# A change to a kernel

A Trainium2 kernel in raw Bass. Each change is traced through the code before it is run; then its result is given, and at the end why.

## The inputs

From the reference program:

~~~python
kernel_name = 'mk_seq_preln_d1_jaxref_r4_1d669d'
~~~

The reference program's inputs, by name, type and shape:

~~~text
L0_attn_x: float32 [8, 1024, 256]
L0_attn_ln_g: float32 [256]
L0_attn_ln_b: float32 [256]
L0_attn_W_in: float32 [256, 1024]
L0_attn_conv_w: float32 [512, 1, 4]
L0_attn_conv_b: float32 [512]
L0_attn_W_xproj: float32 [512, 96]
L0_attn_W_dt: float32 [64, 512]
L0_attn_b_dt: float32 [512]
L0_attn_A_log: float32 [512, 16]
L0_attn_D_param: float32 [512]
L0_attn_W_out: float32 [512, 256]
L0_ffn_Wg: float32 [256, 8]
L0_ffn_bg: float32 [8]
L0_ffn_W1: float32 [8, 256, 512]
L0_ffn_b1: float32 [8, 512]
L0_ffn_W2: float32 [8, 512, 256]
L0_ffn_b2: float32 [8, 256]
L0_ffn_gamma: float32 [256]
L0_ffn_beta: float32 [256]
~~~

## The kernel

This version passes the check below. Parts that the changes do not touch are left out, as marked.

~~~python
from contextlib import ExitStack
import concourse.bass as bass
from concourse import mybir
P = 128
CH = 512
NT = CH // P
EPS = 1e-5
ALU = mybir.AluOpType
ACT = mybir.ActivationFunctionType
AX = mybir.AxisListType
F32 = mybir.dt.float32
I32 = mybir.dt.int32
# ... lines 13 to 19 stand in the diff
            eng.wait_ge(sem, per * c + k)
    else:
        eng.wait_ge(sem, c * per + k)
def wait_apart(eng, passed, waits):
    for sem, per, c, k in waits:
        wait(eng, sem, per, c, k)
        if not isinstance(c, int):
            eng.sem_inc(passed, 1)
def mamba_moe_kernel(nc, x, ln_g, ln_b, W_in, conv_w, conv_b, W_xproj, W_dt, b_dt, A_log, D_param, W_out,
                     Wg, bg, W1, b1, W2, b2, gamma, beta, out):
    B, L, D = x.shape
    DI = W_in.shape[1] // 2
    G = DI // P
    KD = D // P
    N = A_log.shape[1]
    R = W_dt.shape[0]
    TAPS = conv_w.shape[2]
    HALO = TAPS - 1
    NC = B * L // CH
    assert L == 2 * CH and NC % 2 == 0 and NT == 4 and G == 4 and KD == 2 and R + 2 * N == 96
    E = Wg.shape[1]
    T = NC * NT
    xf = x.rearrange("b l d -> (b l) d")
    x_t = xf.rearrange("(c i p) d -> c p i d", p=P, i=NT)
    x1_dram = nc.dram_tensor("x1_scratch", (B * L, D), F32, kind="Internal").ap()
    x1_t = x1_dram.rearrange("(c i p) d -> c p i d", p=P, i=NT)
    b_dram = nc.dram_tensor("b_scratch", (2, 2 * N, CH), F32, kind="Internal").ap()
    xs_dram = nc.dram_tensor("xs_scratch", (E * xs_region(T) + (E - 1) * P, D + 2), F32, kind="Internal").ap()
    F = W1.shape[2]
    KF = F // P
    with ExitStack() as ctx:
        NTT = 2 * T + E - 1
        ident = ctx.enter_context(nc.sbuf_tensor("ident", [P, P], F32))
        turned_h = ctx.enter_context(nc.sbuf_tensor("turned_h", [P, KD * CH], F32))
        tabi = ctx.enter_context(nc.sbuf_tensor("tile_table", [P, 2, NTT], I32))
        landed = turned_h[:, 0:NTT + 1]
        changed = turned_h[:, NTT + 1:2 * NTT + 1]
        aside = turned_h[:, 2 * NTT + 1:2 * NTT + 1 + RING]
        order = turned_h[:, 3 * NTT + 1:4 * NTT + 1].bitcast(I32)
# ... lines 59 to 66 left out
        assert E * KF * D == N * CH
        w2 = rows_c[:]
        experts = []
        for h in range(2):
            half = slice(h * E // 2, (h + 1) * E // 2)
            experts.append((w2.rearrange("p (e k d) -> p e k d", e=E, k=KF)[:, half],
                            W2[half].rearrange("e (k p) d -> p e k d", p=P)))
        w1_all = ctx.enter_context(nc.sbuf_tensor("w1_all", [P, KD * 2 * DI + (N - 4) * CH], F32))
        win_flat = w1_all[:, 0:KD * 2 * DI]
        b_rows = w1_all[:, KD * 2 * DI:]
        delta = ctx.enter_context(nc.sbuf_tensor("delta", [P, G * CH], F32))
        drive_u = ctx.enter_context(nc.sbuf_tensor("drive_u", [P, 2 * CH], F32))
        assert E * D == G * CH and E * KD * F == KD * 2 * DI + (N - 4) * CH and 2 * KD * F == KD * 2 * DI
        w1_t = W1.rearrange("e (p k) f -> p e (k f)", k=KD)
# ... lines 81 to 91 left out
        mamba_block(nc, x_t, x1_t, b_dram, ln_g, ln_b, W_in, conv_w, conv_b, W_xproj, W_dt, b_dt, A_log, D_param,
                    W_out, Wg, bg, xs_dram, ident, turned_h, tabi, landed, changed, aside, tab_e, tab_r, aside_done, scat, order, order_done, acc_dram, rows_c, experts, w_in,
                    win_flat, b_rows, delta, drive_u, expert_rows, w1_parts, w1_in, NC, D, DI, G, KD, N, R, TAPS, HALO)
        moe_block(nc, x1_dram, out.rearrange("b l d -> (b l) d").rearrange("(c i p) d -> c p i d", p=P, i=NT),
                  xs_dram, ident, tabi, aside, tab_e, tab_r, aside_done, scat, order, order_done, acc_dram,
                  w1_all, w1_in, w2, w_in, b1r, b1_in, b2b, gm, bt, small_in, NC, D, KD, E, F)
def early_tiles(nt, experts):
    return CUTS[0] * 2 * nt - experts + 1
def xs_region(tiles):
    return (tiles + 1) * P
def mamba_block(nc, x_t, x1_t, b_dram, ln_g, ln_b, W_in, conv_w, conv_b, W_xproj, W_dt, b_dt, A_log, D_param,
                W_out, Wg, bg, xs_dram, ident, turned_h, tabi, landed, changed, aside, tab_e, tab_r, aside_done, scat, order, order_done, acc_dram, rows_c, experts, w_ready,
                win_flat, b_rows, delta, drive_u, expert_rows, w1_parts, w1_in, NC, D, DI, G, KD, N, R,
# ... lines 105 to 116 left out
    T = NC * NT
    REG = xs_region(T)
    XW = D + 2
    NTT = 2 * T + E - 1
    NE = early_tiles(NT, E)
    NK = len(CUTS) + 1
    NSEG = NK * E
    PADS = E + NTT - 2 * T
# ... lines 125 to 130 left out
    with ExitStack() as ctx:
        def sb(name, shape, dt=F32):
            return ctx.enter_context(nc.sbuf_tensor(name, shape, dt))
        def sem(name):
            return ctx.enter_context(nc.semaphore(name))
        win = win_flat.rearrange("p (k n) -> p k n", k=KD)
# ... lines 137 to 143 left out
        lng = sb("lng", [P, KD])
        lnb = sb("lnb", [P, KD])
# ... lines 146 to 150 left out
        mv = sb("mv", [P, NT, 2])
        eps = sb("eps", [P, 2])
        nm = sb("nm", [P, 2, NT])
# ... lines 154 to 156 left out
        nb = sb("nb", [P, 3, 2, NT])
        sc = sb("sc", [P, 3, NT])
        hT = turned_h[:].rearrange("p (k n) -> p k n", k=KD)
# ... lines 160 to 191 left out
        wg = sb("wg", [P, KD, E])
# ... lines 193 to 198 left out
        rT = xb[:].rearrange("p i d -> p (i d)").rearrange("p (k n) -> p k n", k=KD)
# ... lines 200 to 205 left out
        seen = sb("seen", [P, E])
# ... lines 207 to 259 left out
        meta = sem("row_meta_done")
# ... lines 261 to 312 left out
        EARLY_AT = [CUTS[0] * SG + at for at in (47, 48, 50, 51)] + [(CUTS[0] + 1) * SG + at for at in range(46, 54)] + [
            c * SG + 47 for c in CUTS[1:]]
# ... lines 315 to 321 left out
        def due(at, offset, d, span=SG):
            c, rest = divmod(at - offset, span)
# ... lines 324 to 326 left out
        def there(kind, g, d, c, only):
            if only is not None:
                return c == only
            return (kind, g, d) not in [u[:3] for at, special in ((0, START), (NC - 1, END)) if c == at
                                        for u in special]
        table = [(kind, g, 0, -1, 1, 0) for kind, g in FIRST]
        for c in range(NC + 2):
            table += [(kind, g, c + d, c * SG + at, parts, lag) for kind, g, d, at, parts, lag, only in uses
                      if 0 <= c + d < NC and there(kind, g, d, c, only)]
        for u, v in zip(table[len(FIRST):], table[len(FIRST) + 1:]):
            assert u[3] + u[4] <= v[3] + v[4], (u, v)
# ... lines 338 to 388 left out
        def early_table(q):
            return proj("rank", 0, q)[0:1, 64:64 + 2 * P].rearrange("p (k t) -> p k t", k=2)[:, :, 0:NE]
# ... lines 391 to 394 left out
        def _(sync):
# ... lines 396 to 420 left out
            def load_b(q, m):
# ... lines 422 to 425 left out
                row = 2 * brow(m)
                sync.dma_start(bb[:, row:row + 2, :], b_dram[q % 2, 2 * m:2 * m + 2, :].partition_broadcast(P)
# ... lines 428 to 449 left out
            ):
                with nc.allow_non_contiguous_dma(reason="small weights"):
# ... lines 452 to 495 left out
            for j in range(E, PADS):
                r = E * REG + (j - E) * P
                sync.dma_start(xs_dram[r:r + P, :], pad).then_inc(pad_out, 16)
# ... lines 499 to 503 left out
            for e in range(E // 2):
                end_row = sync.value_load(padi[0:1, e:e + 1], min_val=0, max_val=E * REG - P)
                sync.dma_start(xs_dram[bass.ds(end_row, P), :], pad).then_inc(pad_out, 16)
# ... lines 507 to 510 left out
        def _(dve):
# ... lines 512 to 520 left out
            def stats_b(q):
# ... lines 522 to 524 left out
                for i in range(NT):
                    ins = dve.bn_aggr(mv[:, i, :], st[:, i, :])
                ins.then_inc(ln_step, 1)
            def route_step(q, j):
# ... lines 529 to 539 left out
                elif j in (2, 8):
                    ins = dve.tensor_tensor_scan(cn[:].rearrange(flat), first[:].rearrange(flat),
                                                 equals(q).rearrange(flat), 0.0, ALU.mult, ALU.add)
                elif j in (3, 9):
                    ins = dve.scalar_tensor_tensor(sel[:, j // 9], cn[:], 1.0, equals(q), ALU.is_equal, ALU.mult)
                elif j == 4:
                    ins = dve.scalar_tensor_tensor(lg[:], sel[:, 0], -3e38, logits(q), ALU.mult, ALU.add)
# ... lines 547 to 550 left out
                elif j == 7:
                    dve.wait_ge(meta, 2 * q)
                    ins = dve.tensor_tensor(ex[:], second(q), mx[:], ALU.subtract)
                elif j == 10:
                    dve.wait_ge(proj_full, full("rank", 0, q))
                    ins = dve.tensor_tensor(pick[:], sel[:], ranks(q).unsqueeze(1).broadcast_to([P, 2, NT, E]),
                                            ALU.mult)
                elif j == 11:
                    dve.wait_ge(scat, 16 * 2 * NT * q)
                    with nc.allow_low_precision(reason="one term of the sum is not zero, a row number"):
                        ins = dve.tensor_reduce(sli[:], pick[:], AX.X, ALU.add)
                else:
                    if q == CUTS[0]:
                        dve.wait_ge(tab_e, 4)
                        dve.tensor_tensor_scan(first_end[:, 1:], ones[:, 0:E], full_tiles(q), 0.0, ALU.mult, ALU.add
                                               ).then_inc(tab_e, 1)
                    if q == CUTS[0] + 1:
                        dve.tensor_copy(tabi[0:1, :, 0:NE], early_table(q)).then_inc(tab_e, 1)
# ... lines 569 to 572 left out
            def early_step(j):
                if j == 0:
                    dve.wait_ge(*routed(CUTS[0] - 1, 13))
# ... lines 576 to 583 left out
                elif j == 4:
                    dve.wait_ge(tab_e, 5)
                    ins = dve.tensor_scalar(first_end[:, 1:], first_end[:, 1:], float(NE), None, ALU.min)
# ... lines 587 to 591 left out
                elif j == 7:
                    dve.wait_ge(tab_e, 7)
                    ins = dve.tensor_scalar(first_jump[:], had[:, 0], float(-P), float(REG), ALU.mult, ALU.add)
# ... lines 595 to 597 left out
                elif j == 9:
                    dve.wait_ge(tab_e, 9)
                    ins = dve.tensor_tensor(first_jump[:], first_passed[:], first_jump[:], ALU.mult)
# ... lines 601 to 606 left out
                else:
                    dve.wait_ge(*routed(CUTS[j - 11] - 1, 13))
                    ins = count_tiles(j - 10, base)
                ins.then_inc(tab_e, 1)
            def first_conv(g):
                dve.wait_ge(*emptied("x", g, 0))
                dst = xslot(0, g)
                dve.tensor_scalar(dst, xin[:, g, 0:CH], cw[:, g, 0:1], cb[:, g:g + 1], ALU.mult, ALU.add
                                  ).then_inc(conv_step, 1)
                for k in range(1, TAPS):
                    dve.wait_ge(conv_step, TAPS * g + k)
                    dve.scalar_tensor_tensor(dst, xin[:, g, k:k + CH], cw[:, g, k:k + 1], dst, ALU.mult, ALU.add
# ... lines 619 to 623 left out
            def scan(c, g, n):
# ... lines 625 to 647 left out
                dve.tensor_tensor_scan(dst, decay, drive, init, ALU.mult, ALU.add).then_inc(scan_done, 1)
            def weigh(t, j):
# ... lines 650 to 657 left out
                dve.tensor_tensor(wd[:, s % NWD], states(k, 2), cc[:, n:n + 2, :], ALU.mult
                                  ).then_inc(wd_done, 1)
            def gate(t):
# ... lines 661 to 665 left out
                dve.tensor_tensor(z, ps_y[:], z, ALU.mult).then_inc(gated, 1)
            def last_stats():
# ... lines 668 to 673 left out
                for i in range(NT):
                    dve.wait_ge(last_step, i + 1)
                    dve.bn_aggr(mv[:, i, :], st[:, i, :]).then_inc(last_step, 1)
            def last_rows():
# ... lines 678 to 683 left out
                for i in range(2, NT):
                    ins = dve.tensor_scalar(stage[:, i, 0:D], hx[:, i, :], x_ln[:, 0, i:i + 1], x_ln[:, 1, i:i + 1],
                                            ALU.mult, ALU.add)
# ... lines 687 to 700 left out
            for g in range(G):
                for k in range(TAPS):
                    dve.tensor_scalar(taps[:, g, k, :], ident[:], cw[:, g, k:k + 1], None, ALU.mult)
                ins = dve.tensor_scalar(skipd[:, g, :], ident[:], dp[:, g:g + 1], None, ALU.mult)
# ... lines 705 to 711 left out
            for i in range(NT):
                ins = dve.tensor_scalar(hx[:, i, :], xb[:, i, :], rr[:, 1, 0, i:i + 1], nb[:, 1, 0, i:i + 1],
                                        ALU.mult, ALU.add)
            ins.then_inc(norm_done, 1)
            dve.wait_ge(a_exp, 1)
            dve.tensor_scalar(a_neg[:], a_neg[:], -1.0, None, ALU.mult).then_inc(const_done, 1)
            for g in range(2):
                add_dt(0, g)
            for at in range(STEPS):
# ... lines 721 to 735 left out
                for offset, g in ADD_DT:
                    q = due(at, offset, 1)
                    if q is not None:
                        add_dt(q, g)
                for j, offset in enumerate(STATS):
                    q = due(at, offset, 2)
                    if q is not None:
                        (stats_a, stats_b)[j](q)
                for j, offset in enumerate(ROUTE):
                    q = due(at, offset, -1)
# ... lines 746 to 749 left out
            count = [0]
            def link(ins):
                count[0] += 1
                ins.then_inc(tab_r, 1)
                dve.wait_ge(tab_r, count[0])
# ... lines 755 to 764 left out
            dve.tensor_tensor(changed[0:1, 0:NE - 1], tabi[0:1, 1, 1:NE], tabi[0:1, 1, 0:NE - 1], ALU.not_equal
                              ).then_inc(order_done, 1)
            dve.wait_ge(order_done, 1)
            dve.scalar_tensor_tensor(order[0:1, 0:NE - 1], changed[0:1, 0:NE - 1], 16.0, landed[0:1, 0:NE - 1], ALU.mult,
# ... lines 769 to 774 left out
            link(dve.tensor_tensor_scan(ends[:, 1:], ones[:, 0:NSEG], size, 0.0, ALU.mult, ALU.add))
            link(dve.tensor_tensor(ahead, earlier, ends[:, 0:NSEG], ALU.subtract))
            link(dve.scalar_tensor_tensor(begins[:, 0:NSEG].rearrange("p (k e) -> p k e", e=E),
                                          ahead.rearrange("p (k e) -> p k e", e=E), float(P),
                                          base[:].unsqueeze(1).broadcast_to([P, NK, E]), ALU.mult, ALU.add))
            link(dve.tensor_scalar(begins[:, NSEG:], ends[:, NSEG:], float(-P), float(E * REG), ALU.mult, ALU.add))
            link(dve.tensor_tensor(jump, begins[:, 1:], begins[:, 0:NSEG], ALU.subtract))
            link(dve.tensor_scalar(passed_by, ends[:, 1:], idf[:, 0, 0:1], None, ALU.is_le))
            link(dve.tensor_tensor(jump, passed_by, jump, ALU.mult))
# ... lines 784 to 786 left out
            link(dve.tensor_tensor(next_e, passed_by, next_e, ALU.mult))
            link(dve.tensor_reduce(tile_at[:, 1:2], next_e, AX.X, ALU.add))
            dve.wait_ge(rows_turned, 1)
            link(dve.tensor_copy(tabi[0:1, :, NE:], ps_y[0:1, 2:4, 0:NTT - NE]))
            dve.tensor_tensor(changed[0:1, NE:NTT - 1], tabi[0:1, 1, NE + 1:], tabi[0:1, 1, NE:NTT - 1], ALU.not_equal
                              ).then_inc(order_done, 1)
            dve.wait_ge(order_done, 3)
            dve.scalar_tensor_tensor(order[0:1, NE:NTT - 1], changed[0:1, NE:NTT - 1], 16.0, landed[0:1, NE:NTT - 1],
                                     ALU.mult, ALU.add).then_inc(order_done, 1)
        @block.gpsimd
        def _(pool):
# ... lines 798 to 807 left out
            def factors(q):
                pool.wait_ge(rs_done, 3 * q + 2)
                pool.tensor_tensor(nb[:, q % 3], rr[:, q % 3], nm[:, 0, :].unsqueeze(1).broadcast_to([P, 2, NT]),
                                   ALU.mult).then_inc(prm, 1)
            def factors_x1(q):
                pool.wait_ge(rsr_done, 2 * q + 2)
                pool.tensor_tensor(x_ln[:, 1, :], x_ln[:, 0, :], nm[:, 1, :], ALU.mult).then_inc(prm1, 1)
            def scatter(q, k, i):
                if i == 0:
                    pool.wait_ge(*routed(q, 11))
                    pool.wait_ge(meta, 2 * q + k + 1)
                if (q, k, i) == (NC - 1, 0, 0):
                    pool.wait_ge(xn_dve, 1)
                pool.indirect_dma_start(
                    out=xs_dram, out_offset=bass.IndirectOffsetOnAxis(ap=sli[:, k, i:i + 1], axis=0),
                    in_=rows_from(q, k)[:, i, :], in_offset=None).then_inc(scat, 16)
            def times_u(t):
# ... lines 825 to 831 left out
                pool.tensor_tensor(du[:, g % 2, :], dl[:, g, :], xslot(q, g), ALU.mult).then_inc(du_done, 1)
            def times_b(t, m):
                c, g = t // G, t % G
                k = t * HB + m
                row = 2 * brow(m)
# ... lines 837 to 842 left out
                pool.tensor_tensor(dbu[:, k % NBU], du[:, g % 2, :].unsqueeze(1).broadcast_to([P, 2, CH]),
                                   bb[:, row:row + 2, :], ALU.mult).then_inc(dbu_done, 1)
            def weigh(t, j):
                c, g = t // G, t % G
                n = STAGED[j]
                rows = slice(n, n + 4, 3)
                s = 3 * t + j
                pool.wait_ge(scan_done, t * N + n + 4)
                if c % 2 == 0:
                    pool.tensor_copy(carry[:, g, rows], ss[:, s % 2, :, CH - 1]).then_inc(carry_pool, 1)
# ... lines 853 to 857 left out
                pool.tensor_tensor(wp[:, s % 2], ss[:, s % 2], cc[:, rows, :], ALU.mult
# ... lines 859 to 862 left out
            for at in range(STEPS // 2):
# ... lines 864 to 870 left out
                if at == NC * G * HB + 3:
                    pool.iota(landed, pattern=[[16, (NTT + 3) // 4], [0, 4]], base=0, channel_multiplier=0,
                              allow_small_or_imprecise_dtypes=True).then_inc(counts_made, 1)
                    pool.iota(aside, pattern=[[P, RING]], base=T * P, channel_multiplier=1,
# ... lines 875 to 883 left out
                for offset, k, i in SCATTER:
                    q = due(at, offset, -1, G * HB)
# ... lines 886 to 888 left out
        def _(act):
            def set_halo(q):
# ... lines 891 to 896 left out
                else:
                    act.copy(xin[:, :, 0:HALO], xin[:, :, CH:CH + HALO]).then_inc(halo, 1)
            def inv_std(q, step):
                r = q % 3
                if step == 0:
# ... lines 902 to 904 left out
                    act.mul(nm[:, 0, :], mv[:, :, 0], -1.0)
                    act.activation(pw[:, 0, :], mv[:, :, 1], ACT.Ln, bias=eps[:, 0:1], scale=1.0 + EPS)
                    act.activation(pw[:, 1, :], mv[:, :, 1], ACT.Ln, bias=eps[:, 1:2]).then_inc(rs_done, 1)
# ... lines 908 to 915 left out
            def stats_x1(q, step):
                if q == NC - 1:
                    return
                if step == 0:
# ... lines 920 to 923 left out
                    act.mul(nm[:, 1, :], sums[:], -1.0 / D).then_inc(lnr_step, 1)
                else:
# ... lines 926 to 933 left out
                    for i in range(NT):
                        ins = act.activation(junk[:, i, 0:D], hx[:, i, :], ACT.Square, bias=nm[:, 1, i:i + 1],
                                             accum_out=sqs[:, i:i + 1])
                    ins.then_inc(lnr_step, 1)
            def inv_std_x1(q, step):
# ... lines 939 to 941 left out
                elif step == 0:
                    act.wait_ge(last_step, 2 * NT)
                    act.wait_ge(prm1, q)
                    act.mul(nm[:, 1, :], mv[:, :, 0], -1.0)
                    act.activation(pw1[:], mv[:, :, 1], ACT.Ln, bias=eps[:, 1:2]).then_inc(rsr_done, 1)
# ... lines 947 to 951 left out
            def normalise(q, tiles):
# ... lines 953 to 959 left out
                for i in tiles:
                    ins = act.activation(hx[:, i, :], xb[:, i, :], ACT.Identity, bias=nb[:, r, 0, i:i + 1],
# ... lines 962 to 975 left out
            def row_meta(q, k):
# ... lines 977 to 980 left out
                rows = rows_from(q, k)
                if k == 0:
                    act.copy(stage[:, :, D], wt[:])
                else:
                    for i in range(NT):
                        act.mul(rows[:, i, D:D + 1], ex[:, i:i + 1], wt[:, i:i + 1])
                act.copy(rows[:, :, D + 1], idf[:, 0, q * NT:(q + 1) * NT]).then_inc(meta, 1)
            def weight_exp(q, step):
# ... lines 989 to 994 left out
                else:
                    act.wait_ge(e_done, 3 * q + 2)
                    if q > 0:
                        act.wait_ge(meta, 2 * q)
                    act.activation(wt[:], den[:], ACT.Exp, scale=-1.0).then_inc(e_done, 1)
            def residual_base(q):
# ... lines 1001 to 1003 left out
                for i in range(NT):
                    ins = act.activation(hx[:, i, :], hx[:, i, :], ACT.Identity, bias=nb[:, r, 1, i:i + 1],
                                         scale=sc[:, r, i:i + 1])
                ins.then_inc(xl_done, 1)
            def empty(kind, g, q):
# ... lines 1009 to 1013 left out
                elif kind == "x":
                    if g == 0:
                        act.wait_ge(halo, q + 1)
                    act.copy(xin[:, g, HALO:], src).then_inc(taken, 1)
                elif kind == "z":
                    if g == 0 and q >= 2:
                        act.wait_ge(proj_full, full("out", 1, q - 2))
                    act.copy(zt[:, q % 2, g, :], src).then_inc(taken, 1)
# ... lines 1022 to 1027 left out
                elif kind == "dbc":
# ... lines 1029 to 1031 left out
                    act.copy(dbc[0:R + 2 * N, :], src[0:R + 2 * N, :]).then_inc(taken, 1)
                elif kind == "turnx":
# ... lines 1034 to 1037 left out
                    act.copy(rT[:, g, :], src).then_inc(taken, 1)
# ... lines 1039 to 1042 left out
                elif kind == "turnu":
                    act.wait_ge(tb_done, 2 * NTP * (q * G + g))
                    act.copy(duT[:].rearrange("p i d -> p (i d)"), src).then_inc(taken, 1)
                elif kind == "bturn":
                    act.wait_ge(dg_done, NTP * q)
                    rows = src[:, 0:NT * 2 * N].rearrange("p (i n) -> p i n", i=NT)
                    for p, b in enumerate(BMS):
                        ins = act.copy(bT[:, :, p, :], rows[:, :, 2 * b:2 * b + 2])
                    ins.then_inc(taken, 1)
                elif kind == "out" and q == NC - 1:
                    act.copy(hx[:, 2 * g:2 * g + 2, :], src.rearrange("p (i d) -> p i d", i=2)).then_inc(taken, 1)
# ... lines 1054 to 1058 left out
                else:
                    act.copy(zt[:, q % 2, :, g * P:(g + 1) * P], src.rearrange("p (i d) -> p i d", i=NT)
# ... lines 1061 to 1110 left out
            def keep(k):
                t, n = k // N, k % N
                act.wait_ge(*released(k))
                act.copy(carry[:, t % G, n:n + 2], states(k, 2)[:, :, CH - 1]).then_inc(carry_act, 1)
# ... lines 1115 to 1128 left out
            for dst, src in ((lng[:], ln_g.rearrange("(k p) -> p k", p=P)), (lnb[:], ln_b.rearrange("(k p) -> p k", p=P))):
                with nc.allow_non_contiguous_dma(reason="small weights"):
                    act.dma_start(dst, src).then_inc(w_first, 16)
            for dst, src in ((cw[:], conv_w.rearrange("(g p) o k -> p g (o k)", p=P)),
                             (dp[:], D_param.rearrange("(g p) -> p g", p=P)),
                             (cb[:], conv_b.rearrange("(g p) -> p g", p=P))):
                with nc.allow_non_contiguous_dma(reason="small weights"):
# ... lines 1136 to 1176 left out
            for at in range(STEPS):
# ... lines 1178 to 1202 left out
                for j, offset in enumerate(INV_STD):
                    q = due(at, offset, 2)
                    if q is not None:
                        inv_std(q, j)
                for j, offset in enumerate(STATS_X1):
                    q = due(at, offset, -1)
                    if q is not None:
                        stats_x1(q, j)
                for j, offset in enumerate(INV_STD_X1):
                    q = due(at, offset, -1)
# ... lines 1213 to 1218 left out
                for j, offset in enumerate(EXP_W):
                    q = due(at, offset, -1)
                    if q is not None:
                        weight_exp(q, j)
                for j, offset in enumerate(START_DIAGONALS):
                    if at == offset:
                        diagonals(0, 2 + j)
                for j, offset in enumerate(DIAGONALS):
                    q = due(at, offset, 1)
                    if q:
                        diagonals(q, j)
                for k, offset in enumerate((IDS_0, IDS_1 if at < NC * SG else IDS_0)):
                    q = due(at, offset, -1)
# ... lines 1232 to 1239 left out
            for e in range(E // 2, E):
                end_row = act.value_load(padi[0:1, e:e + 1], min_val=0, max_val=E * REG - P)
                act.dma_start(xs_dram[bass.ds(end_row, P), :], pad).then_inc(pad_out, 16)
        @block.tensor
        def _(pe):
# ... lines 1245 to 1247 left out
            def project(kind, g, q, part, parts):
# ... lines 1249 to 1259 left out
                elif kind == "x":
# ... lines 1261 to 1263 left out
                    for k in range(KD * part // parts, KD * (part + 1) // parts):
                        ins = pe.matmul(dst, win[:, k, g * P:(g + 1) * P], hT[:, k, :],
                                        start=(k == 0), stop=(k == KD - 1))
                elif kind == "z":
                    for k in range(KD * part // parts, KD * (part + 1) // parts):
                        ins = pe.matmul(dst, hT[:, k, g * P:(g + 1) * P], win[:, k, DI:2 * DI],
                                        start=(k == 0), stop=(k == KD - 1))
# ... lines 1271 to 1294 left out
                elif kind == "logit":
                    for k in range(KD):
# ... lines 1297 to 1299 left out
                    for i in range(NT):
                        for k in range(KD):
                            ins = pe.matmul(dst[:, i * E:(i + 1) * E], rT[:, k, i * P:(i + 1) * P], wg[:, k, :],
                                            start=False, stop=(k == KD - 1), skip_group_check=True)
                elif kind == "rank":
# ... lines 1305 to 1309 left out
                    if q == CUTS[0]:
                        pe.wait_ge(tab_e, 4)
                        pe.matmul(dst[:, 64:64 + E], ones[:], over[:, 0], start=False, stop=False, skip_group_check=True)
                    if q == CUTS[0] + 1:
# ... lines 1314 to 1431 left out
            for at in range(STEPS):
# ... lines 1433 to 1439 left out
                for kind, g, d, offset, parts, _, only in uses:
                    for part in range(parts):
                        q = due(at, offset + part, d)
                        if q is not None and there(kind, g, d, q - d, only):
                            project(kind, g, q, part, parts)
            pe.wait_ge(tab_r, 1)
            pe.wait_ge(gated, NC * G)
            pe.matmul(ps_y[:, 1, 0:NSEG], ones[:], over[:, 1:].rearrange("p k e -> p (k e)"), start=True, stop=True
                      ).then_inc(counts_summed, 1)
            pe.wait_ge(tab_r, 14)
            for k in range(2):
                ins = pe.matmul(ps_y[0:1, 2 + k, :], tile_at[:, k:k + 1], ident[:], start=(k == 0), stop=(k == 1),
                                skip_group_check=True)
            ins.then_inc(rows_turned, 1)
def rows_of(t, c):
    return t[c] if isinstance(c, int) else t[bass.ds(c, 1)].rearrange("c p i d -> (c p) i d")
def wait_slot(eng, sem, t, ring, slot, per=16, more=0):
    if isinstance(t, int):
        v = per * (t // ring + 1 + more)
        if v > 0:
            eng.wait_ge(sem, v)
    else:
        wait(eng, sem, per // ring, t, per * (1 + more) - per // ring * slot)
def moe_block(nc, x1_dram, out_t, xs_dram, ident, tabi, aside, tab_e, tab_r, aside_done, scat, order, order_done, acc_dram,
              w1, w1_in, w2, w_in, b1r, b1_in, b2b, gm, bt, small_in, NC, D, KD, E, F):
    KF = F // P
    T = NC * NT
    NTT = 2 * T + E - 1
    NE = early_tiles(NT, E)
# ... lines 1469 to 1475 stand in the diff
    W = CT * D
    PIECES = T // CT
    SLOTS = 4
    LOADS = 8
# ... lines 1480 to 1488 stand in the diff
        def sem(name):
            return ctx.enter_context(nc.semaphore(name))
        b1t = sb("b1_turned", [P, E * KF])
        eps = sb("r_eps", [P, 1])
        x1 = sb("r_x1", [P, T * D])
        ee = sb("ee", [P, LOADS, W])
        yn = sb("yn", [P, 4, W])
# ... lines 1496 to 1505 stand in the diff
        w1s = sb("w1_tile", [P, 2, KD, F])
        hT = sb("e_hT", [P, 2, KF, P])
        ot = sb("ot", [P, 2, D])
        ow = sb("ow", [P, RING, D])
        ps_h = ctx.enter_context(nc.psum_tensor("e_ps_h", [P, 2, 2, CH], F32))
        ps_o = ctx.enter_context(nc.psum_tensor("e_ps_o", [P, 2, CH], F32))
        ps_b = ctx.enter_context(nc.psum_tensor("e_ps_b", [P, 2, CH], F32))
        passed = sem("e_passed")
        b1_done = sem("b1_turned")
        b1_copied = sem("b1_copied")
# ... lines 1516 to 1521 stand in the diff
        h_act = sem("h_done_on_scalar")
        o_full = sem("o_full")
        o_done = sem("o_done")
        o_weighed = sem("o_weighed")
        idx_done = sem("idx_done")
        t_out = [sem(f"tile_stored{i}") for i in range(RING)]
        x1_in = sem("c_x1_loaded")
        x1_up = sem("x1_slices_ready")
# ... lines 1530 to 1536 stand in the diff
        done = sem("c_done")
        o_out = sem("out_stored")
        block = ctx.enter_context(nc.Block())
        def tiles(eng, body, extra, rest):
            for s in range(PEEL):
                body(s, s % RING)
            with eng.Fori(0, TURNS) as i:
                for r in range(PEEL, PEEL + RING):
                    body(i * RING + r, r % RING)
                extra(i)
            eng.wait_ge(tab_r, 15)
            for s in range(NE, NTT + LAG):
# ... lines 1549 to 1555 stand in the diff
        def pieces_at(s):
            return [c for c in range(LAST_PIECE) if PIECE_AT[c] == s] if isinstance(s, int) else []
        def real(t):
            return not isinstance(t, int) or 0 <= t < NTT
        def inner(par, j):
            return ps_h[:, par, j // 2, j % 2 * P:j % 2 * P + P]
        def there(c):
            return 0 <= c < PIECES
        def piece(c):
            return x1[:, c * W:(c + 1) * W]
        def rows_of(t, c):
            n = NT // CT
            return t[c // n][:, c % n * CT:c % n * CT + CT, :]
        def batch(c):
            return next(j for j, (first, count) in enumerate(BATCHES) if first <= c < first + count)
        def ends_batch(c):
            return there(c) and sum(BATCHES[batch(c)]) == c + 1
        def part(i):
            return x1[:, bass.ds(i * W, W)].rearrange("p (j d) -> p j d", d=D)
        @block.sync
        def _(sync):
            def load_tile(t, slot):
                if real(t):
# ... lines 1579 to 1591 stand in the diff
                if there(c):
                    k = next(k for k in range(len(CUTS) + 1) if k == len(CUTS) or c < CUTS[k] * NT // CT)
                    if c == (CUTS[k - 1] * NT // CT if k else 0):
                        for slot in range(RING):
                            sync.wait_ge(t_out[slot], 16 * len(range(slot, BEFORE[k], RING)))
                    b = c % LOADS
                    if c >= LOADS:
                        sync.wait_ge(scaled, c - LOADS + 1)
                    sync.dma_start(ee[:, b].rearrange("p (i d) -> p i d", i=CT), rows_of(acc_t, c)).then_inc(c_in[b], 16)
            sync.wait_ge(tab_e, 14)
            tiles(sync, load_tile, nothing, load_piece)
        @block.vector
        def _(dve):
            dve.memset(eps[:], EPS).then_inc(x1_up, 1)
            dve.wait_ge(aside_done, 1)
            dve.wait_ge(b1_done, 1)
            dve.tensor_copy(b1t[:], ps_b[:, 0, 0:E * KF]).then_inc(b1_copied, 1)
            dve.wait_ge(b1_copied, 1)
            dve.wait_ge(small_in, 16 * 3)
# ... lines 1611 to 1619 stand in the diff
                    t = s - 1
                    e = dve.value_load(tabi[0:1, 1, bass.ds(t, 1)], min_val=0, max_val=E - 1)
                    wait(dve, h_full, 1, t, 1)
                    wait(dve, o_full, 1, t, -1)
                    for j in range(KF // 2):
                        ins = dve.tensor_scalar(hT[:, 1 - par, j, :], inner(1 - par, j),
                                                b1t[:, bass.ds(e * KF + j, 1)], 0.0, ALU.add, ALU.max)
                    ins.then_inc(h_done, 1)
                if real(s - 2):
                    t, old = s - 2, (slot + 2) % RING
                    e = dve.value_load(tabi[0:1, 1, bass.ds(t, 1)], min_val=0, max_val=E - 1)
                    wait(dve, o_full, 1, t, 1)
                    wait(dve, o_weighed, 1, t, -1)
                    dve.tensor_tensor(ot[:, par, :], ps_o[:, par, 0:D], b2b[:, bass.ds(e * D, D)], ALU.add
# ... lines 1634 to 1639 stand in the diff
                    dve.tensor_scalar(ow[:, old, :], ot[:, par, :], meta[:, old, 0:1], None, ALU.mult
                                      ).then_inc(o_weighed, 1)
            def add_beta(i):
                dve.wait_ge(x1_in, i * 16 + 16)
                dve.tensor_tensor(part(i), part(i), bt.unsqueeze(1).broadcast_to([P, CT, D]), ALU.add
                                  ).then_inc(x1_up, 1)
            def gather(c):
                b = c % SLOTS
                dve.wait_ge(c_in[c % LOADS], 16 * (c // LOADS + 1))
                if c > 0:
                    dve.wait_ge(c_stat, 2 * c)
                for i in range(CT):
                    ins = dve.bn_stats(st[:, i, :], ee[:, c % LOADS, i * D:i * D + D])
# ... lines 1653 to 1662 stand in the diff
                    dve.wait_ge(done, c - 3)
                dve.tensor_tensor(yn[:, c % 4].rearrange("p (i d) -> p i d", d=D),
# ... lines 1665 to 1670 stand in the diff
                    scale(c - 3)
            tiles(dve, tile_step, add_beta, piece_step)
        @block.gpsimd
        def _(pool):
            def store_tile(s, slot):
                for c in pieces_at(s):
                    piece_step(c)
                if real(s - 2):
                    t, old = s - 2, (slot + 2) % RING
                    wait_apart(pool, passed, [(o_weighed, 1, t, 1), (idx_done, 1, t, 1)])
                    if real(t - 2):
                        earlier = (old + 2) % RING
                        wait_slot(pool, t_out[earlier], t - 2, RING, earlier)
                        if not isinstance(t, int):
                            pool.sem_inc(passed, 1)
                    last = (old + 3) % RING
                    if isinstance(t, int) and (0 < t <= RING or t == NE):
                        wait_slot(pool, t_out[last], t - 1, RING, last)
                    elif real(t - 1):
                        rows = pool.value_load(order[0:1, bass.ds(t - 1, 1)], min_val=16, max_val=16 * NTT)
                        pool.wait_ge(t_out[last], rows)
                        pool.sem_inc(passed, 1)
# ... lines 1693 to 1713 stand in the diff
            tiles(pool, store_tile, nothing, piece_step)
        @block.scalar
        def _(act):
            act.preload_act_table_set("natural_log_exp_and_others")
            act.wait_ge(tab_e, 14)
            act.wait_ge(w1_in, 16 * (E - 1))
            act.wait_ge(b1_copied, 1)
            def tile_step(s, slot):
                par = slot % 2
                if real(s):
                    e = act.value_load(tabi[0:1, 1, bass.ds(s, 1)], min_val=0, max_val=E - 1)
# ... lines 1725 to 1733 stand in the diff
                    wait(act, h_full, 1, t, 1)
                    wait(act, o_full, 1, t, -1)
                    for j in range(KF // 2, KF):
                        ins = act.activation(hT[:, 1 - par, j, :], inner(1 - par, j), ACT.Relu,
                                             bias=b1t[:, bass.ds(e * KF + j, 1)])
                    ins.then_inc(h_act, 1)
                for c in pieces_at(s):
                    piece_step(c)
            def load_x1(i):
                act.wait_ge(x1_up, i + 1)
                act.dma_start(part(i), x1_dram[bass.ds(i * (CT * P), CT * P), :]
                              .rearrange("(j p) d -> p j d", p=P)).then_inc(x1_in, 16)
            def factors(j):
                c, count = BATCHES[j]
                slots = slice(c % SLOTS, c % SLOTS + count)
# ... lines 1749 to 1755 stand in the diff
            def normalise(c):
                b = c % SLOTS
                act.wait_ge(c_nb, batch(c) + 1)
                act.wait_ge(c_rs, 2 * batch(c) + 2)
                for i in range(CT):
                    ins = act.activation(ee[:, c % LOADS, i * D:i * D + D], ee[:, c % LOADS, i * D:i * D + D], ACT.Identity,
                                         bias=nb[:, b, i:i + 1], scale=rs[:, b, i:i + 1])
                ins.then_inc(normed, 1)
            def store(c):
                act.wait_ge(done, c + 1)
                act.dma_start(rows_of(out_t, c), piece(c).rearrange("p (i d) -> p i d", i=CT)).then_inc(o_out, 16)
            def piece_step(c):
                if there(c - 2):
# ... lines 1769 to 1776 stand in the diff
        def _(pe):
            pe.wait_ge(b1_in, 16)
            pe.transpose(ps_b[:, 0, 0:E * KF], b1r, ident[0:E * KF, 0:E * KF]).then_inc(b1_done, 1)
            def spin(times):
                for _ in range(times):
                    pe.matmul(ps_b[:, 1, 0:P], ident[:], ident[:], start=True, stop=True)
            pe.wait_ge(tab_e, 14)
            pe.wait_ge(w_in, 16 * 2)
            spin(14)
            def tile_step(s, slot):
                par = slot % 2
                if real(s - 1):
                    t = s - 1
                    wait(pe, x_turned, 1, t, 1)
                    wait(pe, w1_set, 1, t, 1)
                    wait(pe, h_done, 1, t, -1)
                    wait(pe, h_act, 1, t, -1)
                    for j in range(KF):
                        for k in range(KD):
                            ins = pe.matmul(inner(1 - par, j), w1s[:, 1 - par, k, j * P:(j + 1) * P],
                                            xT[:, 1 - par, :, k, :], start=(k == 0), stop=(k == KD - 1))
                    ins.then_inc(h_full, 1)
                if real(s - 2):
                    t = s - 2
                    e = pe.value_load(tabi[0:1, 1, bass.ds(t, 1)], min_val=0, max_val=E - 1)
                    wait(pe, h_done, 1, t, 1)
                    wait(pe, h_act, 1, t, 1)
                    wait(pe, o_done, 1, t, -1)
                    for k in range(KF):
                        ins = pe.matmul(ps_o[:, par, 0:D], hT[:, par, k, :],
                                        w2[:, bass.ds((e * KF + k) * D, D)], start=(k == 0), stop=(k == KF - 1))
# ... lines 1808 to 1832 left out
~~~

## The check

Each version is built for the chip and then run in the instruction-level simulator with its race detector on. The run must end, and the outputs must be finite and agree with the reference within bounds. A version can fail by a data race, a semaphore race, a deadlock, NaN or inf, wrong values, a read of memory that it has not written, or a refusal by the build. The simulator fills memory that was never written with NaN and refuses most reads of bytes that still belong to an earlier tile.

## Change 1, to the kernel above

~~~diff
--- before.py
+++ after.py
@@ -13,7 +13,7 @@
 U32 = mybir.dt.uint32
 RING = 4
 BLK = 32
-CUTS = (11, 14)
+CUTS = (8, 11, 14)
 def wait(eng, sem, per, c, k):
     if isinstance(c, int):
         if per * c + k > 0:
@@ -1469,7 +1469,7 @@
     NSEG = E * (len(CUTS) + 1)
     LAG = 2
     QB = P // BLK
-    PARTS = QB + 1
+    QW = D // QB
     PEEL = LAG + 5 + (NE - LAG - 5) % RING
     TURNS = (NE - PEEL) // RING
     CT = 2
@@ -1480,9 +1480,11 @@
     LAST_PIECE = CUTS[-1] * NT // CT
     BATCHES = [*((c, 2) for c in range(0, LAST_PIECE, 2)), *((c, 1) for c in range(LAST_PIECE, PIECES))]
     BEFORE = [CUTS[k] * 2 * NT + E - 1 for k in range(len(CUTS))] + [NTT]
-    PIECE_AT = [101 + c * 35 // LAST_PIECE for c in range(LAST_PIECE)]
+    HELD_BACK = CUTS[-2] * NT // CT
+    PIECE_AT = [BEFORE[0] + 7 + c * (BEFORE[-2] - BEFORE[0]) // HELD_BACK for c in range(HELD_BACK)]
+    PIECE_AT += [BEFORE[-2] + 7 + c * 10 // (LAST_PIECE - HELD_BACK) for c in range(LAST_PIECE - HELD_BACK)]
     acc_t = acc_dram[0:T * P, :].rearrange("(c i p) d -> c p i d", i=NT, p=P)
-    assert TURNS + NTT - NE >= PIECES and PIECE_AT[-1] < NTT + LAG
+    assert PIECES <= TURNS + PIECE_AT[0] - NE and PIECE_AT[-1] < NTT + LAG
     with ExitStack() as ctx:
         def sb(name, shape, dt=F32):
             return ctx.enter_context(nc.sbuf_tensor(name, shape, dt))
@@ -1496,10 +1498,8 @@
         st = sb("r_st", [P, CT, 6])
         mv = sb("r_mv", [P, SLOTS, CT, 2])
         rs = sb("r_rs", [P, SLOTS, CT])
-        nm = sb("r_nm", [P, SLOTS, CT])
         nb = sb("r_nb", [P, SLOTS, CT])
-        xt = sb("xt", [P, RING, QB, D // QB])
-        xm = sb("xm", [P, RING, 2])
+        xt = sb("xt", [P, RING, QB, QW + 2])
         meta = sb("e_meta", [P, RING, 2])
         idx = sb("idx", [P, RING, 1], U32)
         xT = sb("xT", [P, 2, QB, KD, BLK])
@@ -1516,6 +1516,7 @@
         t_in = [sem(f"tile_loaded{i}") for i in range(RING)]
         x_turned = sem("x_turned")
         meta_copied = sem("meta_copied")
+        meta_act = sem("meta_copied_on_scalar")
         w1_set = sem("w1_tile_set")
         h_full = sem("h_full")
         h_done = sem("h_done")
@@ -1530,7 +1531,6 @@
         c_in = [sem(f"c_loaded{i}") for i in range(LOADS)]
         c_stat = sem("c_stats")
         c_rs = sem("c_rs_done")
-        c_nm = sem("c_minus_mean")
         c_nb = sem("c_offsets")
         normed = sem("normed")
         scaled = sem("scaled")
@@ -1549,7 +1549,7 @@
                 body(s, s % RING)
                 if TURNS + s - NE < PIECES:
                     extra(TURNS + s - NE)
-            for c in range(LAST_PIECE, PIECES + 6):
+            for c in range(LAST_PIECE, PIECES + 7):
                 rest(c)
         def nothing(_):
             pass
@@ -1579,13 +1579,12 @@
                     off = sync.value_load(tabi[0:1, 0, bass.ds(t, 1)], min_val=0, max_val=xs_dram.shape[0] - P)
                     if isinstance(t, int) and t == 0:
                         sync.wait_ge(scat, 16 * 2 * T)
-                    wait_apart(sync, passed, [(x_turned, 1, t, 1 - RING), (meta_copied, 1, t, 1 - RING)])
+                    wait_apart(sync, passed, [(meta_copied, 1, t, 1 - RING), (meta_act, 1, t, 1 - RING)])
                     rows = xs_dram[bass.ds(off, P), :].rearrange("(j b) d -> b j d", b=BLK)
                     for i in range(QB):
-                        sync.dma_start(xt[i * BLK:(i + 1) * BLK, slot], rows[:, :, i * D // QB:(i + 1) * D // QB]
+                        n = QW if i < QB - 1 else QW + 2
+                        sync.dma_start(xt[i * BLK:(i + 1) * BLK, slot, :, 0:n], rows[:, :, i * QW:i * QW + n]
                                        ).then_inc(t_in[slot], 16)
-                    with nc.allow_non_contiguous_dma(reason="a weight and a row number for each row"):
-                        sync.dma_start(xm[:, slot], xs_dram[bass.ds(off, P), D:]).then_inc(t_in[slot], 16)
                 for c in pieces_at(t):
                     load_piece(c)
             def load_piece(c):
@@ -1611,9 +1610,13 @@
             def tile_step(s, slot):
                 par = slot % 2
                 if real(s):
-                    wait_slot(dve, t_in[slot], s, RING, slot, per=16 * PARTS)
+                    wait_slot(dve, t_in[slot], s, RING, slot, per=16 * QB)
                     wait(dve, h_full, 1, s, -1)
-                    dve.transpose(xT[:, par], xt[:, slot].rearrange("p j (a k) -> p j k a", k=KD)).then_inc(x_turned, 1)
+                    dve.transpose(xT[:, par], xt[:, slot, :, 0:QW].rearrange("p j (a k) -> p j k a", k=KD)).then_inc(x_turned, 1)
+                    wait(dve, o_weighed, 1, s, 1 - RING)
+                    for j in range(QB // 2):
+                        ins = dve.tensor_copy(meta[j * BLK:(j + 1) * BLK, slot, :], xt[P - BLK:, slot, j, QW:])
+                    ins.then_inc(meta_copied, 1)
                 for c in pieces_at(s):
                     piece_step(c)
                 if real(s - 1):
@@ -1634,6 +1637,7 @@
                                       ).then_inc(o_done, 1)
                     wait_slot(dve, t_out[old], t, RING, old, more=-1)
                     wait(dve, meta_copied, 1, t, 1)
+                    wait(dve, meta_act, 1, t, 1)
                     dve.tensor_tensor(idx[:, old, :], meta[:, old, 1:], aside[:, old:old + 1], ALU.min
                                       ).then_inc(idx_done, 1)
                     wait(dve, o_done, 1, t, 1)
@@ -1653,10 +1657,18 @@
                 ins.then_inc(c_stat, 1)
                 dve.wait_ge(c_stat, 2 * c + 1)
                 if c >= SLOTS:
-                    dve.wait_ge(c_rs, 2 * batch(c - SLOTS) + 1)
+                    dve.wait_ge(c_nb, batch(c - SLOTS) + 1)
                 for i in range(CT):
                     ins = dve.bn_aggr(mv[:, b, i, :], st[:, i, :])
                 ins.then_inc(c_stat, 1)
+            def offset(j):
+                c, count = BATCHES[j]
+                slots = slice(c % SLOTS, c % SLOTS + count)
+                dve.wait_ge(c_rs, 2 * j + 2)
+                if c >= SLOTS:
+                    dve.wait_ge(normed, c + count - SLOTS)
+                dve.scalar_tensor_tensor(nb[:, slots, :], mv[:, slots, :, 0], -1.0, rs[:, slots, :], ALU.mult, ALU.mult
+                                         ).then_inc(c_nb, 1)
             def scale(c):
                 dve.wait_ge(normed, c + 1)
                 if c >= 4:
@@ -1665,6 +1677,8 @@
                                   ee[:, c % LOADS].rearrange("p (i d) -> p i d", d=D),
                                   gm.unsqueeze(1).broadcast_to([P, CT, D]), ALU.mult).then_inc(scaled, 1)
             def piece_step(c):
+                if ends_batch(c - 1):
+                    offset(batch(c - 1))
                 if there(c):
                     gather(c)
                 if there(c - 3):
@@ -1693,21 +1707,11 @@
                     pool.indirect_dma_start(
                         out=acc_dram, out_offset=bass.IndirectOffsetOnAxis(ap=idx[:, old, :], axis=0),
                         in_=ow[:, old, :], in_offset=None, compute_op=ALU.add).then_inc(t_out[old], 16)
-            def offset(j):
-                c, count = BATCHES[j]
-                slots = slice(c % SLOTS, c % SLOTS + count)
-                pool.wait_ge(c_rs, 2 * j + 2)
-                pool.wait_ge(c_nm, j + 1)
-                if c >= SLOTS:
-                    pool.wait_ge(normed, c + count - SLOTS)
-                pool.tensor_tensor(nb[:, slots, :], nm[:, slots, :], rs[:, slots, :], ALU.mult).then_inc(c_nb, 1)
             def finish(c):
                 pool.wait_ge(scaled, c + 1)
                 pool.wait_ge(x1_up, c + 2)
                 pool.tensor_tensor(piece(c), piece(c), yn[:, c % 4], ALU.add).then_inc(done, 1)
             def piece_step(c):
-                if ends_batch(c - 1):
-                    offset(batch(c - 1))
                 if there(c - 4):
                     finish(c - 4)
             pool.wait_ge(order_done, 2)
@@ -1725,9 +1729,11 @@
                     wait(act, h_full, 1, s, -1)
                     act.copy(w1s[:, par].rearrange("p k f -> p (k f)"), w1[:, bass.ds(e * (KD * F), KD * F)]
                              ).then_inc(w1_set, 1)
-                    wait_slot(act, t_in[slot], s, RING, slot, per=16 * PARTS)
+                    wait_slot(act, t_in[slot], s, RING, slot, per=16 * QB)
                     wait(act, o_weighed, 1, s, 1 - RING)
-                    act.copy(meta[:, slot, :], xm[:, slot]).then_inc(meta_copied, 1)
+                    for j in range(QB // 2, QB):
+                        ins = act.copy(meta[j * BLK:(j + 1) * BLK, slot, :], xt[P - BLK:, slot, j, QW:])
+                    ins.then_inc(meta_act, 1)
                 if real(s - 1):
                     t = s - 1
                     e = act.value_load(tabi[0:1, 1, bass.ds(t, 1)], min_val=0, max_val=E - 1)
@@ -1749,7 +1755,6 @@
                 act.wait_ge(c_stat, 2 * (c + count))
                 if c >= SLOTS:
                     act.wait_ge(c_nb, batch(c + count - 1 - SLOTS) + 1)
-                act.mul(nm[:, slots, :], mv[:, slots, :, 0], -1.0).then_inc(c_nm, 1)
                 act.activation(rs[:, slots, :], mv[:, slots, :, 1], ACT.Ln, bias=eps[:]).then_inc(c_rs, 1)
                 act.wait_ge(c_rs, 2 * j + 1)
                 act.activation(rs[:, slots, :], rs[:, slots, :], ACT.Exp, scale=-0.5).then_inc(c_rs, 1)
@@ -1769,8 +1774,8 @@
                     normalise(c - 2)
                 if ends_batch(c):
                     factors(batch(c))
-                if there(c - 5):
-                    store(c - 5)
+                if there(c - 6):
+                    store(c - 6)
             tiles(act, tile_step, load_x1, piece_step)
             act.wait_ge(o_out, 16 * PIECES)
         @block.tensor
~~~

### Trace

1. Hunks in order.
 - `CUTS` goes from (11, 14) to (8, 11, 14). This changes NE, NK, NSEG, `EARLY_AT` and `BEFORE`.
 - `PARTS` goes and `QW = D // QB` comes.
 - `PIECE_AT` is rebuilt around `HELD_BACK`, with a new assert.
 - `nm` and `xm` are dropped, and `xt` becomes [P, 4, 4, 66].
 - Semaphore `meta_act` is added and `c_nm` removed.
 - The tail loop runs to PIECES + 7.
 - Sync issues four loads per tile and waits on `meta_copied` and `meta_act`.
 - DVE copies half of `meta`; ACT copies the other half.
 - `offset` moves from Pool to DVE, and `bn_aggr` now waits on `c_nb`.
 - ACT drops its `mul`, and its store lags by 6.

2. Sizes. `E * D == G * CH` with D = 256 gives E = 8, and `2 * KD * F == KD * 2 * DI` gives F = 512, KF = 4, N = 16. A cut at 14 fits NC = 16, so T = 64, NTT = 135 and PIECES = 32. NE = 8·8 − 7 = 57. PEEL = 7 + 50 % 4 = 9 and TURNS = 48 / 4 = 12. The loop covers s = 9..56 and the tail starts at 57, with no gap.

3. Piece schedule. `BEFORE` = [71, 95, 119, 135], LAST_PIECE = 28, HELD_BACK = 22. The first list is 78 + c·48//22: 78, 80, 82, ..., c = 16 at 112, c = 21 at 123. The second is 126, 127, 129, 131, 132, 134. All are distinct and 134 < 137. The assert reads 32 <= 12 + 78 − 57 = 33, so it holds.

4. Can sync block for ever on `t_out`? At t = 78 it wants 71 stores; tile 70 is stored at Pool step 72, needing loads only to 72. At 112 (c = 16) it wants 95, and tile 94 goes at step 96. At 126 (c = 22) it wants 119, and tile 118 goes at step 120. At c = 28, after the loop, it wants all 135. No cycle.

5. Are pieces 0..15 final after 71 tiles? Chunks 0..7 give 64 tiles' worth of rows, plus at most one partial tile for each of 8 experts: 64 + 7 = 71. The lower bound of full tiles is 64 − 7 = 57 = NE, so the early table is filled by full tiles. Both match.

6. Early table steps. `EARLY_AT` now has 4 + 8 + 2 = 14 entries. j = 12 uses `CUTS[1]`, j = 13 `CUTS[2]`, in range. `tab_e`: j = 0..3 give 4, the scan 5, j = 4..11 reach 13, and the copy 14, which is what MoE waits for; j = 12 and 13 give 15 and 16. The gap of 3 chunks between the first two cuts is as before. The copy takes 57 of 128 columns. The late copy takes NTT − NE = 78 columns, still under 128. NSEG = 32 fits the `ps_y` bank. The declarations of `over`, `ends` and `size`, and some `link` lines, are left out; the visible ones are written in NK and NSEG.

7. `order`. Early entries are 0..55. Pool's t = 57 = NE takes the plain `wait_slot`, skipping entry 56. t = 58 reads entry 57, written by DVE before its MoE code. Pool has waited on `o_weighed` from a later DVE instruction, which closes it.

8. Tile load. For i = 0..2, n = 64 columns; for i = 3, n = 66, columns 192..257 of D + 2 = 258, in bounds. Partition 96 + b, index j, columns 64:66 holds the weight and number of row 32j + b. Both copies read `xt[P - BLK:, slot, j, QW:]` into `meta[32j:32j+32]`: shapes [32, 2], with starts 96 and 0/32/64/96. Columns 64:66 on partitions 0..95 are never written; does anything read them? The transpose takes `0:QW` only, so no. Partitions come from dim 0 in every operand, as the Trainium skill's SBUF page asks; that page states no rule tying input and output starts.

9. Counts. Four DMAs give 64 per tile. For tile 4m + slot, the symbolic wait is 16t + 64 − 16·slot = 64(m + 1). Could increments for t + 4 meet a wait for t? Sync first needs `meta_copied` and `meta_act` at t + 1, each incremented after its engine's `t_in` wait, so no.

10. Dropping the `x_turned` wait in sync: is the transpose's read still covered? The copy that increments `meta_copied` follows the transpose on DVE. The Trainium skill's VectorE page says a next op does not start until the pipe empties, with an exception for instructions that are not held. Its PSUM page calls that queue strict FIFO. The first copy's input starts in quadrant 3 while the transpose's starts in 0, so that copy is a held instruction and starts after every earlier one has finished. Closed.

11. `meta` reuse. Tile s overwrites the slot of s − 4. Both writers wait on `o_weighed` ≥ s − 3, incremented by the last DVE reader. DVE waits for both halves before `idx`, and Pool reads only `idx` and `ow`. DVE at step s issued that `o_weighed` at step s − 2, so it does not wait on its own future.

12. `offset(j)` on DVE. It reads `mv`, written by the same engine: `c_rs` ≥ 2j + 2 comes from ACT after `c_stat` ≥ 2(c + count), so the read is ordered. Writing `nb` waits for `normed` ≥ c + count − 4: for the pair at 4 that is 2, for single 28 it is 25, both exact. `mv` reuse in `gather(c)` waits for `c_nb` ≥ batch(c − 4) + 1; at c = 4 that is 1, given by `offset(0)` in step 2; at c = 31, batch 13 gives 14, from step 28. This also covers ACT's Ln read through `c_rs`. `rs` reuse still waits on `c_nb`. Operands are SBUF [P, count, 2], one quadrant.

13. Deadlock among pieces. DVE step 2j + 2 needs ACT factors at step 2j + 1, which need `gather(2j + 1)`. ACT normalise(2j) at step 2j + 2 needs `offset(j)`, issued first in DVE's step. DVE scale(c − 3) needs ACT step c − 1. ACT runs pieces at the end of its tile step while DVE runs them in the middle; distinct `PIECE_AT` values put ACT's piece c − 1 at an earlier s, whose inputs need no DVE work past that s. No cycle.

14. Tail. Steps 28..38: offset for piece 31 at 32, finish(31) at 35, store(31) at 37. `add_beta` runs i = 12..31 at s = 57..76, before 78. No use of `nm`, `xm`, `c_nm` or `PARTS` stays in the printed lines of `moe_block`. Semaphore count is unchanged, and `xt` plus removals grows by only tens of bytes.

15. Weighing. The riskiest new access is sync refilling `xt` without an `x_turned` wait, closed by the later DVE copy that increments `meta_copied`. The residual risk lies in left-out table code with a third cut. Nothing printed fails, so a pass is forecast.

Verdict before the run: it passes the check (chance of passing: 80 in 100).

### Result

The version passed the check.

## Why change 1 passed

A near version failed with a data race:

~~~text
RaceCondition: Serialization hazard (Pool instruction with Q7 core 0 reading SBUF partitions 96-111 then Pool instruction with Q7 core 6 reading SBUF partitions 96-111): the earlier instruction is Pool instruction #919 and engine Pool is only synchronized with Pool instructions through #911 when the current instruction issues; two Q7 cores both reading, or both writing, the same 16 SBUF partitions at the same time can corrupt data and hang the Pool engine (seen on trn2 hardware). Make the Pool engine wait for the earlier instruction's completion before it issues the current one.
Earlier instruction:
[cut]
~~~

From that version to this one (the hunks that bear on the fault; 2 others are left out):

~~~diff
--- before.py
+++ after.py
@@ -1613,4 +1614,8 @@
                     wait(dve, h_full, 1, s, -1)
                     dve.transpose(xT[:, par], xt[:, slot, :, 0:QW].rearrange("p j (a k) -> p j k a", k=KD)).then_inc(x_turned, 1)
+                    wait(dve, o_weighed, 1, s, 1 - RING)
+                    for j in range(QB // 2):
+                        ins = dve.tensor_copy(meta[j * BLK:(j + 1) * BLK, slot, :], xt[P - BLK:, slot, j, QW:])
+                    ins.then_inc(meta_copied, 1)
                 for c in pieces_at(s):
                     piece_step(c)
@@ -1633,4 +1638,5 @@
                     wait_slot(dve, t_out[old], t, RING, old, more=-1)
                     wait(dve, meta_copied, 1, t, 1)
+                    wait(dve, meta_act, 1, t, 1)
                     dve.tensor_tensor(idx[:, old, :], meta[:, old, 1:], aside[:, old:old + 1], ALU.min
                                       ).then_inc(idx_done, 1)
@@ -1682,12 +1688,4 @@
         def _(pool):
             def store_tile(s, slot):
-                if real(s):
-                    wait_apart(pool, passed, [(o_weighed, 1, s, 1 - RING), (idx_done, 1, s, 1 - RING)])
-                    wait_slot(pool, t_in[slot], s, RING, slot, per=16 * QB)
-                    if not isinstance(s, int):
-                        pool.sem_inc(passed, 1)
-                    for j in range(QB):
-                        ins = pool.tensor_copy(meta[j * BLK:(j + 1) * BLK, slot, :], xt[P - BLK:, slot, j, QW:])
-                    ins.then_inc(meta_copied, 1)
                 for c in pieces_at(s):
                     piece_step(c)
@@ -1732,4 +1730,9 @@
                     act.copy(w1s[:, par].rearrange("p k f -> p (k f)"), w1[:, bass.ds(e * (KD * F), KD * F)]
                              ).then_inc(w1_set, 1)
+                    wait_slot(act, t_in[slot], s, RING, slot, per=16 * QB)
+                    wait(act, o_weighed, 1, s, 1 - RING)
+                    for j in range(QB // 2, QB):
+                        ins = act.copy(meta[j * BLK:(j + 1) * BLK, slot, :], xt[P - BLK:, slot, j, QW:])
+                    ins.then_inc(meta_act, 1)
                 if real(s - 1):
                     t = s - 1
~~~

The easiest place to break was the engine that lifts each row's weight and number out of `xt`. All four copies read `xt[P - BLK:, slot, j, QW:]`, partitions 96 to 127.

The near version ran them as `pool.tensor_copy`. Q7 cores are counted from the operand's start partition, so core 0 read 96-111. The message names core 6 on the same partitions; that fits a Pool operand starting at 0. The other party is likely `store_tile`'s `pool.indirect_dma_start`, whose offsets `idx[:, old, :]` start at partition 0, issued after the copies; the printed part of the message names neither source line. Pool was synchronized only through #911 while the earlier instruction was #919. The `t_in` and `o_weighed` waits stand ahead of the copies, and the waits ahead of that DMA, on `o_weighed` and `idx_done` for tile s − 2, do not wait for the copies just issued.

This version removes the Pool block. DVE copies j = 0, 1 and ACT copies j = 2, 3, so the printed MoE Pool compute is only `finish`, with start-0 operands, and each partition group keeps one core. The rule comes from the message; the GPSIMD page adds that consecutive Pool instructions are no barrier between cores.

The split stays ordered by `wait(dve, meta_copied, 1, t, 1)` and its `meta_act` twin before `idx`. The simulator pass does not settle chip behaviour; not run there.

The trace in hindsight. The forecast was right. Steps 8 to 11 carried the forecast, though none of them tests the near version's fault: where the copies read, the 64-per-tile count, the later DVE copy whose `meta_copied` increment covers the transpose, and the reuse of `meta` after `o_weighed`. The recount agrees: NE 57, TURNS 12, pieces from 78 to 134, the assert 32 <= 33. The trace did not ask what these partition-96 reads would mean on Pool, nor check the start partitions of the Pool work that remains. NC = 16 in step 2 was inferred, not printed. Step 6 rested partly on left-out table code with a third cut; the pass settles that doubt for the simulator's check.

To carry over. When small copies with operands at a non-zero start partition are placed on or moved off Pool, work out which Q7 core touches each 16-partition group in neighbouring Pool instructions, and look for a wait on Pool's own earlier completion.
